# A change to a kernel

A Trainium2 kernel in raw Bass. Each change is traced through the code before it is run; then its result is given, and at the end why.

## The inputs

From the reference program:

~~~python
kernel_name = 'mk_gnn_resnorm_d2_gnn_r8_173e5e'
~~~

The reference program's inputs, by name, type and shape:

~~~text
x: float32 [6250, 128]
src: int32 [200000]
dst: int32 [200000]
L0_gnn_W1: float32 [128, 128]
L0_gnn_b1: float32 [128]
L0_gnn_W2: float32 [256, 128]
L0_gnn_b2: float32 [128]
L0_gnn_W3: float32 [128, 128]
L0_gnn_b3: float32 [128]
L1_gnn_W1: float32 [128, 128]
L1_gnn_att_src1: float32 [128]
L1_gnn_att_dst1: float32 [128]
L1_gnn_b1: float32 [128]
L1_gnn_W2: float32 [128, 128]
L1_gnn_att_src2: float32 [128]
L1_gnn_att_dst2: float32 [128]
L1_gnn_b2: float32 [128]
~~~

## The kernel

This version passes the check below. Parts that the changes do not touch are left out, as marked.

~~~python
from contextlib import ExitStack
import concourse.bass as bass
from concourse import mybir
from concourse.alu_op_type import AluOpType as ALU
F32 = mybir.dt.float32
I32 = mybir.dt.int32
BF16, U8 = mybir.dt.bfloat16, mybir.dt.uint8
ACT = mybir.ActivationFunctionType
AX_X = mybir.AxisListType.X
P = 128
BIG = 1.0e30
SLOPE = 0.2
# ... lines 13 to 15 left out
        self.sem, self.n = sem, 0
# ... lines 17 to 20 left out
    at, groups = 0, []
# ... lines 22 to 35 left out
def edge_network(nc, t, out):
# ... lines 37 to 43 left out
    W = F + 2
# ... lines 45 to 54 left out
    NT = -(-(L + N) // P)
# ... lines 56 to 74 left out
    TILES, PER = 8, 3
    supers = [(a, min(a + TILES, NT)) for a in range(0, NT, TILES)]
    NS = len(supers)
    LOADS = 7
    HALF = NB // LOADS
    assert HALF * LOADS == NB
    UNITS = NS * NB
    XG = 10
    xgroups = [(c, min(c + XG, L)) for c in range(0, L, XG)]
    NX = len(xgroups)
    QROWS, QUARTERS = 32, 4
    QGROUPS = -(-NX // QUARTERS)
    BAR = 2.0 ** 110
    digit_loads = [(w, q, 0, XG, q * QGROUPS, min((q + 1) * QGROUPS, L // XG)) for w in range(3) for q in range(QUARTERS)]
    digit_loads += [(w, QUARTERS - 1, 0, L % XG, NX - 1, NX) for w in range(3) if L % XG]
    DIGIT_LOADS = 16 * len(digit_loads)
    assert 3 * XG < QROWS and QROWS * QUARTERS == P and NB <= 64
    RINGX, RINGL = 4, 3
    RINGC, RINGA = 3, 3
    CAP = 1.0e30
# ... lines 95 to 101 stand in the diff
    rank_rows = nc.dram_tensor("rank_rows", (2, P * BL), BF16).ap()
    first_ranks = nc.dram_tensor("first_ranks", (1, P * CB), I32).ap()
    Q_table = nc.dram_tensor("Q_table", (NP, F), F32).ap()
    run_max = nc.dram_tensor("run_max", (P * L, F), F32).ap()
    counts = nc.dram_tensor("counts", (NT, P, NB * P), U8).ap()
    low_rows = nc.dram_tensor("low_rows", (1, P * L), BF16).ap()
    digit_planes = nc.dram_tensor("digit_planes", (3, P * L), BF16).ap()
    side_table = nc.dram_tensor("side_table", (NP + P, 2), F32).ap()
    run_tops = nc.dram_tensor("run_tops", (P * BL, 1), F32).ap()
    target_rows = nc.dram_tensor("target_rows", (1, NT * P), F32).ap()
    target_hots = nc.dram_tensor("target_hots", (NT, P, 3, P), F32).ap()
    row_table = nc.dram_tensor("row_table", (2, NT * P), F32).ap()
    run_rows = nc.dram_tensor("run_rows", (NT * P, F + 1), F32).ap()
    with ExitStack() as ctx:
        def sb(name, shape, dt=F32):
            return ctx.enter_context(nc.sbuf_tensor(name, shape, dt))
        def sem(name):
            return ctx.enter_context(nc.semaphore(name))
        def nodes(flat, width):
# ... lines 121 to 148 left out
        before = sb("before", [P, 1], I32)
# ... lines 150 to 184 left out
        windows = sb("windows", [P, NT, 2])
        ones_b = sb("ones_b", [PARTS, P], BF16)
        part_b, part_f, part_rest = sb("part_b", [P, PARTS, TILES], BF16), sb("part_f", [P, TILES, PARTS + 2]), sb("part_rest", [P, 2, TILES])
        slope_src, steep_src = sb("slope_src", [P, NB]), sb("steep_src", [P, NB])
        src_high_b, src_low_b = sb("src_high_b", [P, NB], BF16), sb("src_low_b", [P, NB], BF16)
        ps = [ctx.enter_context(nc.psum_tensor(f"ps{i}", [P, 512], F32)) for i in range(8)]
# ... lines 191 to 207 left out
        at = RINGE * 3 * P
# ... lines 209 to 215 left out
        at = RINGX * XG * P // 2
# ... lines 217 to 224 left out
        FD = TILES * P
        x_rows, y_rows = (work[:, a * FD:(a + 2) * FD].rearrange("p (s e) -> p s e", s=2) for a in (0, 2))
# ... lines 227 to 229 left out
        at = RINGA * FD
# ... lines 231 to 233 left out
        window_hot = ring_b[:, at + 4 * P:at + 4 * P + FD].rearrange("p (k e) -> p k e", e=P)
        last_equal, last_carry = window_hot, x_rows[:, NS % 2, :].rearrange("p (k e) -> p k e", e=P)
        e_last = ring_b[:, at + 4 * P + FD:at + 4 * P + 2 * FD]
        row_stage = digit_of[:, :, :].rearrange("p e r -> p (e r)").bitcast(F32)[0:PARTS + 2, 0:512]
        y_parts = [pair[0:PARTS, 0, 0:FD], digit_a[0:PARTS, 0:FD]]
        def e_slot(u):
            return e_last if u % 4 == 3 else e_first[:, u % 4, :]
        count_ring = ring_a[:, :].bitcast(U8)[:, 0:RINGC * TILES * HALF * P].rearrange(
            "p (s k e) -> p s k e", s=RINGC, k=TILES)
        def sums_of(tau):
            at, j = divmod(tau, TILES)
            bank = (PER * at + j // PER) % BANKS
            return ps[bank][:, (j % PER) * (F + 1):(j % PER + 1) * (F + 1)]
        def in_bank(u):
            return u % NB % 4 == 1
        def banked_until(u):
            return sum(in_bank(x) for x in range(u))
        NZ = banked_until(UNITS)
        NC = UNITS - NZ
        TURNS = 5 * NZ + 1
        def direct_until(u):
            return u - banked_until(u)
        def summed(layer, units):
            return layer * (UNITS + NS) + units + units // NB
        def z_half(u, half):
            i, h = divmod(u, NB)
            n = (supers[i][1] - supers[i][0]) * P
            return slice(half * 512, min(half * 512 + 512, n)), min(512, n - half * 512), 1 + 5 * banked_until(u) + 3 * half
# ... lines 262 to 270 stand in the diff
            first, n = supers[i][0] * P, (supers[i][1] - supers[i][0]) * P
# ... lines 272 to 281 stand in the diff
        flat = t["dst"].rearrange("p l -> (p l)")
        flat_dst = flat.rearrange("(c e) -> c e", e=P)
        quads = [(g, a, min(4, j1 - j0 - a)) for g, (j0, j1) in enumerate(groups) for a in range(0, j1 - j0, 4)]
        NQ = len(quads)
        last_of = {g: i for i, (g, a, n) in enumerate(quads)}
        ROUND = RING * 2
        ROUNDS = sum(n == 4 and j1 - j0 == G for (g, a, n) in quads for j0, j1 in [groups[g]]) // ROUND
        assert RING == 3 and all(groups[g] == (g * G, g * G + G) for g in range(RING * ROUNDS))
        PER_ROUND = RB + 1
        use_round = [0] + [1 + (u - 1) // PER_ROUND for u in range(1, NU)]
        use_quad = [4] + [ROUND * use_round[u] + (u - 1) % PER_ROUND * ROUND // PER_ROUND for u in range(1, NU)]
        assert PER_ROUND % 2 == 0 and use_quad[-1] < NQ - 4 and NT + 1 < ROUNDS
        uses_of = {i: [u for u in range(NU) if use_quad[u] == i] for i in range(NQ)}
        key_quad = [use_quad[key_use[tau]] for tau in range(NT)]
        edges_at = {max(2, key_quad[tau] - 4): tau for tau in range(NT)}
        hots_at = {key_quad[tau] + 4: tau for tau in range(NT)}
        keys_at = {key_quad[tau] + 2: tau for tau in range(NT)}
        assert len(edges_at) == len(keys_at) == len(hots_at) == NT and max(hots_at) < NQ
        in_half = [(g % RING, a // 4) for (g, a, n) in quads]
# ... lines 301 to 305 left out
        def node_value(b, use):
            k0, k1 = batches[b]
            return 16 * (k1 - k0) * use
        q_parts = [(0, 12), (12, 24), (24, 36), (36, 44), (44, NB)]
        quads7 = [[(c0, min(4, k1 - c0)) for c0 in range(k0, k1, 4)] for k0, k1 in batches]
        triples7 = [[(c0, min(3, k1 - c0)) for c0 in range(k0, k1, 3)] for k0, k1 in batches]
        assert all(len(q) == 2 and len(tr) == 3 for q, tr in zip(quads7, triples7))
        dve = Tally(sem("dve"))
        cf_loaded, lf_loaded, w_loaded = sem("cf_loaded"), sem("lf_loaded"), sem("w_loaded")
        x_loaded = [sem(f"x_loaded{b}") for b in range(B)]
        chunks_loaded, srcT_loaded, src_loaded, firsts_loaded = (
            sem(n) for n in ("chunks_loaded", "srcT_loaded", "src_loaded", "firsts_loaded"))
        node_rows = [sem(f"nodes{b}") for b in range(B)]
        q_landed = [[sem(f"q_slot{i}_half{h}") for h in range(2)] for i in range(RING)]
        w_landed = [[sem(f"w_slot{i}_half{h}") for h in range(2)] for i in range(RING)]
        b_landed = [sem(f"b_slot{i}") for i in range(RINGB)]
        edges_landed = [sem(f"edge_slot{i}") for i in range(RINGE)]
        low_landed = [sem(f"low_slot{i}") for i in range(RINGX)]
# ... lines 324 to 330 stand in the diff
        counts_stored = [sem(f"count_tile{i}") for i in range(2)]
        low_stored, sides_zeroed, sides_stored, tops_stored, out_stored = (
            sem(n) for n in ("low_stored", "sides_zeroed", "sides_stored", "tops_stored", "out_stored"))
        runs_stored = [sem(f"run_rows{i}") for i in range(2)]
        consts_made, blanks_made = (
            sem(n) for n in ("consts_made", "blanks_made"))
        hist_hot, hist_done, cnt_made, counted, rows_made = (
            sem(n) for n in ("hist_hot", "hist_done", "cnt_made", "counted", "rows_made"))
        total_made, total_summed, pair_made, folded = (
            sem(n) for n in ("total_made", "total_summed", "pair_made", "folded"))
        x_turning, x_turned, h_made, h_biased = (sem(n) for n in ("x_turning", "x_turned", "h_made", "h_biased"))
        pq_made, p_added, q_copied = sem("pq_made"), sem("p_added"), sem("q_copied")
        rows_counted, ends_made, starts_made = (sem(n) for n in ("rows_counted", "ends_made", "starts_made"))
        path_made, link_spread, src_listed = (sem(n) for n in ("path_made", "link_spread", "src_listed"))
        digits_blank, digits_landed = sem("digits_blank"), sem("digits_landed")
        att_turned, att_t_copied, att_made, att_copied = (
            sem(n) for n in ("att_turned", "att_t_copied", "att_made", "att_copied"))
        onto_made, placed, relued, multiplied, scan_done, turned_back, evacuated = (
# ... lines 349 to 356 left out
        sides_made, sides_turned, sides_copied, window_spread, window_copied = (
            sem(n) for n in ("sides_made", "sides_turned", "sides_copied", "window_spread", "window_copied"))
        exped, weighed, masked, unit_summed = (sem(n) for n in ("exped", "weighed", "masked", "unit_summed"))
        window_split, bank_turned = sem("window_split"), sem("bank_turned")
        hots_made, hots_stored, last_landed = sem("hots_made"), sem("hots_stored"), sem("last_landed")
        same_landed = [sem(f"same_slot{i}") for i in range(2)]
        sums_copied, run_summed, runs_copied = (sem(n) for n in ("sums_copied", "run_summed", "runs_copied"))
        own_scored, own_exped, end_weighed, own_scaled, out_summed = (
            sem(n) for n in ("own_scored", "own_exped", "end_weighed", "own_scaled", "out_summed"))
        def sync_program(sync):
# ... lines 367 to 424 left out
            for layer in range(2):
# ... lines 426 to 429 left out
                def load_low(g):
# ... lines 431 to 437 left out
                    sync.dma_start(low_ring[:, g % RINGX, 0:(c1 - c0) * P],
                                   low_rows[:, c0 * P:c1 * P].to_broadcast([P, (c1 - c0) * P])).then_inc(low_landed[g % RINGX], 16)
                def load_digits():
                    sync.wait_ge(digits_blank, layer + 1)
                    for w, quarter, j0, j1, g0, g1 in digit_loads:
                        row, n = quarter * QROWS + w * XG + j0, g1 - g0
                        plane = digit_planes[w, :]
                        if j1 == XG:
                            piece = plane[g0 * XG * P:g1 * XG * P].rearrange("(g j e) -> j g e", j=XG, e=P)[j0:j1, :, :]
                        else:
                            piece = plane[g0 * XG * P:(g0 * XG + j1) * P].rearrange("(g j e) -> j g e", g=1, e=P)
                        at = (g0 - quarter * QGROUPS) * P
                        sync.dma_start(digit_rows[row:row + j1 - j0, at:at + n * P].rearrange("p (g e) -> p g e", e=P), piece).then_inc(
# ... lines 451 to 458 left out
                def load_counts(q):
                    a, e = supers[q // LOADS]
# ... lines 461 to 472 left out
                def load_windows_of(i):
                    a, e = supers[i]
                    for tau in range(a, e, 2):
# ... lines 476 to 478 left out
                        for k in range(2):
                            sync.dma_start(windows[:, tau + k, :], side_table[bass.ds(at[k], P), :]).then_inc(windows_landed[i % 2], 16)
# ... lines 481 to 494 left out
                for q in range(RINGC + 2, NS * LOADS):
                    if q == RINGC + 2:
                        load_windows_of(1)
                    elif q > LOADS and q % LOADS == 2 and q // LOADS + 1 < NS:
# ... lines 499 to 510 left out
        def pool_program(pool):
# ... lines 512 to 536 left out
            def gather_q(g):
                j0, j1 = groups[g]
                for j in range(j0, j1):
                    half, first = divmod(j - j0, 4)
                    if g >= RING and first == 0:
                        pool.wait_ge(placed, quad_of[g - RING, 4 * half] + 1)
                    pool.indirect_dma_start(
                        out=q_ring[:, g % RING, j - j0, :], out_offset=None, in_=Q_table,
                        in_offset=bass.IndirectOffsetOnAxis(ap=srcT_i[:, j:j + 1], axis=0)).then_inc(q_landed[g % RING][half], 16)
# ... lines 546 to 571 left out
            for layer in range(2):
# ... lines 573 to 581 left out
                for tau in range(NT):
                    pool.wait_ge(runs_copied, layer * NT + tau + 1)
# ... lines 584 to 593 left out
        def scalar_program(scalar):
# ... lines 595 to 610 left out
            scalar.dma_start(P_compact.rearrange("(p c l) f -> p c (l f)", p=P, c=WINDOWS // P // 2),
                             zero_wide[:, :].unsqueeze(1).to_broadcast([P, WINDOWS // P // 2, 2 * F])).then_inc(compact_zeroed, 16)
            scalar.dma_start(side_table[NP:NP + P, :].rearrange("(c e) a -> c (e a)", c=1), zero_wide[0:1, 0:2 * P]).then_inc(sides_zeroed, 16)
            for q, k0 in enumerate(range(0, NB, 4)):
                n = min(4, NB - k0) * P
                scalar.wait_ge(x_turning, q + 1)
                scalar.activation(turned[:, k0 * P:k0 * P + n], ps[6 + q % 2][:, 0:n], ACT.Copy).then_inc(x_turned, 1)
# ... lines 618 to 622 left out
            for q, k0 in enumerate(range(0, NB, 2)):
# ... lines 624 to 627 left out
                scalar.activation(q_stage[:, k0:k0 + n, :], both[:, :, 1, :], ACT.Copy).then_inc(q_copied, 1)
# ... lines 629 to 647 left out
            def evacuate(i):
# ... lines 649 to 652 left out
                scalar.activation(o_ring[:, g % RINGO, a:a + n, :],
                                  ps[4 + i % 2][:, 0:n * P].rearrange("p (c f) -> p c f", f=F), ACT.Copy).then_inc(evacuated, 1)
            def load_ranks(g):
# ... lines 656 to 659 left out
                scalar.dma_start(b_ring[:, g % RINGB, :, 0:(j1 - j0) * P],
                                 rank_rows[:, j0 * P:j1 * P].unsqueeze(0).to_broadcast([P, 2, (j1 - j0) * P])).then_inc(b_landed[g % RINGB], 16)
# ... lines 662 to 666 left out
            def read_bank(u):
                kind, tau, b = uses[u]
                bank = ps[6 + u % 2]
                scalar.wait_ge(bank_filled, u + 1)
                if kind == "key":
# ... lines 672 to 674 left out
                    scalar.activation(low_key[:, tau % 2, :], bank[:, 0:P], ACT.Copy).then_inc(bank_read, 1)
# ... lines 676 to 679 left out
                scalar.activation(count_tile[:, tau % 2, :, r0:r1],
                                  bank[:, 0:(r1 - r0) * NB].rearrange("p (r h) -> p h r", h=NB), ACT.Copy).then_inc(bank_read, 1)
# ... lines 682 to 685 left out
            def load_edges(tau):
# ... lines 687 to 697 left out
                scalar.dma_start(target_ring[:, slot, :], target_rows[:, tau * P:(tau + 1) * P].to_broadcast([P, P])).then_inc(
# ... lines 699 to 753 left out
            def copy_turned(pc, function):
                for q, (c0, n) in enumerate(quads7[pc % B]):
                    scalar.wait_ge(proj_turned, 2 * pc + q + 1)
                    scalar.activation(turned1[:, c0 * P:(c0 + n) * P], ps[6 + q][:, 0:n * P], function).then_inc(proj_copied, 1)
            def copy_projected(pc):
                for q, (c0, n) in enumerate(triples7[pc % B]):
                    blk = projected(pc, q)[:, 0:n * W].rearrange("p (k f) -> p k f", f=W)
                    scalar.wait_ge(proj_att, 3 * pc + q + 1)
                    scalar.activation(tab[:, c0:c0 + n, 0:F], blk[:, :, 0:F], ACT.Copy).then_inc(proj_tab, 1)
            scalar.wait_ge(scan_done, NQ)
            scalar.wait_ge(ones_made, 1)
            for b in range(B + 3):
                if b >= 3:
                    copy_projected(b - 3)
                if 2 <= b < B + 2:
                    copy_turned(b - 2, ACT.Copy)
                if 1 <= b < B + 1:
                    normalise(*batches[b - 1], b - 1)
                if b < B:
# ... lines 773 to 785 stand in the diff
                    scalar.wait_ge(weighed, layer * NC + direct_until(u + 1))
                    scalar.activation(e_slot(u)[:, 0:n], e_slot(u)[:, 0:n], ACT.Exp, bias=slope_src[:, h:h + 1]).then_inc(exped, 1)
                def load_hots(i):
                    a, e = supers[i]
                    if i:
                        scalar.wait_ge(window_spread, spreads(layer, i))
                    scalar.dma_start(window_hot[:, 0:e - a, :], target_hots[a:e, :, 2, :].rearrange("k p e -> p k e")).then_inc(targets_landed, 16)
                def load_same(tau):
                    scalar.dma_start(same_ring[:, tau % 2, :, :], target_hots[tau, :, 0:2, :]).then_inc(same_landed[tau % 2], 16)
                def load_last():
                    scalar.wait_ge(window_spread, spreads(layer, NS))
# ... lines 797 to 816 stand in the diff
                        scalar.dma_start(rows[:, i % 2, c:c + n], row_table[a:a + 1, at:at + n].to_broadcast([P, n])).then_inc(rows_landed, 16)
                def begin_bank(u, half):
                    i, h = divmod(u, NB)
                    columns, n, turns = z_half(u, half)
                    if half == 0:
                        scalar.wait_ge(window_split, 2 * (layer * NS + i) + 2)
                    scalar.wait_ge(bank_turned, layer * TURNS + turns)
                    if half == 0 and banked_until(u):
                        scalar.wait_ge(exped, unit0 + max(x for x in range(u) if in_bank(x)) + 1)
                    scalar.activation(ps[ZBANK][:, 0:n], r_rows[:, i % 2, columns], ACT.Relu, bias=steep_src[:, h:h + 1]).then_inc(bank_turned, 1)
                def exponents_of_bank(u, half):
                    i, h = divmod(u, NB)
                    columns, n, turns = z_half(u, half)
                    if half == 0 and (layer or u >= 4):
                        scalar.wait_ge(masked, unit0 + max(u - 3, 0))
                    scalar.wait_ge(bank_turned, layer * TURNS + turns + 2)
                    one = scalar.activation(e_slot(u)[:, columns], ps[ZBANK][:, 0:n], ACT.Exp, bias=slope_src[:, h:h + 1])
                    one.then_inc(exped if half else bank_turned, 1)
                def copy_sums(tau):
                    if tau % TILES < PER:
                        scalar.wait_ge(unit_summed, summed(layer, (tau // TILES + 1) * NB) - 1)
                    else:
                        scalar.wait_ge(unit_summed, summed(layer, (tau // TILES + 1) * NB))
                    if layer or tau >= 3:
                        scalar.wait_ge(run_summed, tile0 + max(tau - 2, 0))
                    scalar.activation(sums_sb[:, tau % 3, 0:F + 1], sums_of(tau), ACT.Copy).then_inc(sums_copied, 1)
                def copy_runs(tau):
                    scalar.wait_ge(run_summed, tile0 + tau + 1)
                    uses_before = layer * len(range(tau % 2, NT, 2)) + tau // 2
                    if uses_before:
                        scalar.wait_ge(runs_stored[tau % 2], 16 * uses_before)
                    scalar.activation(runs_sb[:, tau % 2, 0:F + 1], ps[7][:, P:P + F + 1], ACT.Copy).then_inc(runs_copied, 1)
                scalar.wait_ge(scores_split, layer + 1)
                if layer == 0:
                    scalar.wait_ge(hots_stored, 16 * NT)
# ... lines 852 to 859 stand in the diff
                        begin_bank(1, 0)
                        exponents_of_bank(1, 0)
                        begin_bank(1, 1)
                    if u + 2 < UNITS and in_bank(u + 2):
                        begin_bank(u + 2, 0)
                    if not in_bank(u):
                        exponents(u)
                    if u + 2 < UNITS and in_bank(u + 2):
                        exponents_of_bank(u + 2, 0)
                        begin_bank(u + 2, 1)
                    if u + 1 < UNITS and in_bank(u + 1):
                        exponents_of_bank(u + 1, 1)
                    if i and h == 1:
                        for tau in range(supers[i - 1][0], supers[i - 1][0] + PER):
                            copy_sums(tau)
                    if rows_at(i + 1, h) == 0:
                        load_hots(i + 1)
                    if rows_at(i + 1, h) == 8:
                        copy_parts(i + 1, 0)
                    if rows_at(i + 1, h) == 12:
                        load_rows(i + 1, 0)
                        copy_parts(i + 1, 1)
                    if rows_at(i + 1, h) == 16:
                        load_rows(i + 1, 1)
# ... lines 884 to 887 left out
                    if i == NS - 1 and h == LAST_AT:
# ... lines 889 to 899 left out
                def scale_own(b):
                    scalar.wait_ge(end_weighed, WEIGH_LAST * layer + (1 if b < B - 1 else 2))
                    for k in range(*batches[b]):
                        scalar.activation(tab[:, k, 0:F], tab[:, k, 0:F], ACT.Copy, scale=two[:, 1, k:k + 1]).then_inc(own_scaled, 1)
# ... lines 904 to 923 left out
        def vector_program(vector):
# ... lines 925 to 932 left out
            vector.tensor_tensor(hot_high, digit_row[:, 0:NB].unsqueeze(1).to_broadcast([P, CB, NB]),
                                 cf_f[:, 1, :].unsqueeze(2).to_broadcast([P, CB, NB]), ALU.is_equal).then_inc(hist_hot, 1)
            vector.tensor_tensor(hot_low, digit_row[:, :].unsqueeze(1).to_broadcast([P, CB, P]),
                                 cf_f[:, 0, :].unsqueeze(2).to_broadcast([P, CB, P]), ALU.is_equal).then_inc(hist_hot, 1)
# ... lines 937 to 955 left out
            vector.tensor_copy(column_of[:, :, :], digit_row[:, 0:NB].unsqueeze(2).to_broadcast([P, NB, ROWS])).then_inc(dve.up(), 1)
            vector.tensor_copy(digit_of[:, :, :], digit_row[:, :].unsqueeze(2).to_broadcast([P, P, ROWS])).then_inc(dve.up(), 1)
# ... lines 958 to 963 left out
            def count_rows(b):
                k0, k1 = batches[b]
                vector.wait_ge(node_rows[b], node_value(b, 1))
                for a, e in short(k0, k1):
                    vector.tensor_tensor(below[:, a:e, :], dst_rows[:, a:e, :],
                                         next_n[:, a:e].unsqueeze(2).to_broadcast([P, e - a, P]), ALU.is_lt).then_inc(dve.up(), 1)
# ... lines 970 to 982 left out
            for a, e in spans:
                vector.tensor_tensor_scan(rank[:, a:e], ones[:, 0:1].to_broadcast([P, e - a]), fresh[:, a:e],
# ... lines 985 to 993 left out
            vector.tensor_tensor(pair[:, 0, :].rearrange("p (c e) -> p c e", e=P), by_chunk,
                                 first_rank[:, :].unsqueeze(2).to_broadcast([P, CB, P]), ALU.subtract).then_inc(pair_made, 1)
            vector.tensor_scalar(first_rank_i[:, :], first_rank[:, :], total[:, 1:2], -1.0, ALU.add, ALU.add).then_inc(pair_made, 1)
            count_rows(1)
            for q, k0 in enumerate(range(0, NB, 2)):
# ... lines 999 to 1001 left out
                vector.tensor_tensor(p_stage[:, k0:k0 + n, :], both[:, :, 0, :],
                                     bias["b2"][:, :].unsqueeze(1).to_broadcast([P, n, F]), ALU.add).then_inc(p_added, 1)
# ... lines 1004 to 1037 left out
            for which, (low, high, n) in enumerate(((lf_low, lf_high, NB), (v_low, v_high, NT))):
                vector.tensor_tensor(low, digit_row[:, :].unsqueeze(1).to_broadcast([P, CB, P]),
                                     lf_f[:, which, 0, :].unsqueeze(2).to_broadcast([P, CB, P]), ALU.is_equal).then_inc(hist_hot, 1)
                vector.tensor_tensor(high, digit_row[:, 0:n].unsqueeze(1).to_broadcast([P, CB, n]),
                                     lf_f[:, which, 1, :].unsqueeze(2).to_broadcast([P, CB, n]), ALU.is_equal).then_inc(hist_hot, 1)
# ... lines 1043 to 1086 left out
            def list_digits(step):
# ... lines 1088 to 1093 left out
                elif step == 7:
                    vector.wait_ge(dve.sem, dve.n)
                elif step != 6:
# ... lines 1097 to 1141 left out
            def high_keys(tau):
                bank = ps[6 + key_use[tau] % 2]
                vector.wait_ge(bank_filled, key_use[tau] + 1)
                vector.scalar_tensor_tensor(out=high_key[:, tau % 2, :], in0=target_ring[:, tau % RINGE, :], scalar=-64.0,
                                            in1=bank[:, P:2 * P], op0=ALU.mult, op1=ALU.add).then_inc(decoded, 1)
            def hots_of(tau):
# ... lines 1148 to 1152 left out
                vector.scalar_tensor_tensor(out=hot_stage[:, 1, :], in0=targets, scalar=v["target"][:, max(tau - 1, 0):max(tau - 1, 0) + 1],
                                            in1=last_col[:, 0:1].to_broadcast([P, P]), op0=ALU.is_equal, op1=ALU.mult)
                vector.tensor_scalar(hot_stage[:, 2, :], targets, window_col[:, tau:tau + 1], None, ALU.is_equal).then_inc(hots_made, 1)
            def one_hots(tau, b):
# ... lines 1157 to 1163 left out
                vector.tensor_tensor(hot_rows[:, slot, :, 0:r1 - r0], digit_of[:, :, 0:r1 - r0],
                                     low_key[:, tau % 2, r0:r1].unsqueeze(1).to_broadcast([P, P, r1 - r0]), ALU.is_equal)
                vector.tensor_tensor(hot_cols[:, slot, :, 0:r1 - r0], column_of[:, :, 0:r1 - r0],
                                     high_key[:, tau % 2, r0:r1].unsqueeze(1).to_broadcast([P, NB, r1 - r0]), ALU.is_equal).then_inc(hot_made, 1)
# ... lines 1168 to 1205 left out
            def by_columns(h_row):
                return h_row.unsqueeze(2).to_broadcast([P, NB, XG])
            def by_digits(j_row):
                return j_row.unsqueeze(1).to_broadcast([P, NB, XG])
# ... lines 1210 to 1267 left out
            for layer in range(2):
                unit0, tile0 = layer * UNITS, layer * NT
# ... lines 1270 to 1355 left out
                copy_sides(0)
                def split_window(i):
                    first, n = supers[i][0], supers[i][1] - supers[i][0]
                    column = windows[:, first:first + n, 1]
                    vector.wait_ge(windows_landed[i % 2], windows_value(layer, i))
                    if layer or i:
                        vector.wait_ge(window_spread, spreads(layer, i))
                    for a in range(PARTS):
                        rest = part_rest[:, a - 1, 0:n] if a else column
                        vector.tensor_copy(part_b[:, a, 0:n], rest).then_inc(dve.up(), 1)
                        vector.wait_ge(dve.sem, dve.n)
                        one = vector.tensor_copy(part_f[:, 0:n, a], part_b[:, a, 0:n])
                        if a == 0:
                            vector.tensor_copy(part_f[:, 0:n, PARTS:PARTS + 2], windows[:, first:first + n, :])
                        if a + 1 < PARTS:
                            vector.tensor_tensor(part_rest[:, a, 0:n], rest, part_b[:, a, 0:n], ALU.subtract).then_inc(dve.up(), 1)
                            vector.wait_ge(dve.sem, dve.n)
                    one.then_inc(window_split, 1)
# ... lines 1374 to 1381 stand in the diff
                def weigh(u):
                    i, h = divmod(u, NB)
                    n = (supers[i][1] - supers[i][0]) * P
                    if in_bank(u):
                        return
                    if u >= 4:
                        vector.wait_ge(masked, unit0 + u - 3)
                    vector.scalar_tensor_tensor(out=e_slot(u)[:, 0:n], in0=x_rows[:, i % 2, 0:n], scalar=steep_src[:, h:h + 1],
                                                in1=y_rows[:, i % 2, 0:n], op0=ALU.add, op1=ALU.max).then_inc(weighed, 1)
                def mask(u):
                    i, h = divmod(u, NB)
                    q, c = i * LOADS + h // HALF, h % HALF
                    k = supers[i][1] - supers[i][0]
                    n = k * P
                    vector.wait_ge(counts_landed[q % RINGC], counts_value[layer * NS * LOADS + q])
                    vector.wait_ge(exped, unit0 + u + 1)
                    if layer or u >= RINGA:
                        vector.wait_ge(unit_summed, summed(layer, max(u - RINGA + 1, 0)))
# ... lines 1400 to 1409 left out
                counts_value = totals([q % RINGC for q in range(NS * LOADS)] * 2, [16] * (2 * NS * LOADS))
# ... lines 1411 to 1414 left out
                for u in range(UNITS):
# ... lines 1416 to 1425 left out
                    if i + 1 < NS and h == SPREAD_AT:
# ... lines 1427 to 1431 left out
                for b, (k0, k1) in enumerate(batches):
# ... lines 1433 to 1440 left out
                    if layer == 0:
                        for a, e in short(k0, k1):
                            left = vector.tensor_tensor(E1[:, a:e, 0:F], E1[:, a:e, 0:F],
                                                        bias["c1"][:, :].unsqueeze(1).to_broadcast([P, e - a, F]), ALU.add)
# ... lines 1445 to 1468 left out
        def tensor_program(tensor):
# ... lines 1470 to 1516 left out
            def spread(column, bank):
                return tensor.matmul(bank, lhsT=column.to_broadcast([P, P]), rhs=ident[:, :], start=True, stop=True)
# ... lines 1519 to 1529 left out
            tensor.matmul(ps[1][:, 256:256 + NT], lhsT=ident[:, 0:1].to_broadcast([P, P]), rhs=v["s0"][:, :], start=True, stop=True).then_inc(link_spread, 1)
# ... lines 1531 to 1538 left out
            def place(i, count=int, groups_done=int):
# ... lines 1540 to 1545 left out
                for c in range(n):
                    piece = ps[i % 2][:, c * P:(c + 1) * P]
                    tensor.matmul(piece, lhsT=q_ring[:, g % RING, a + c, :], rhs=ident[:, :], start=True, stop=False, is_transpose=True)
                    m = tensor.matmul(piece, lhsT=w_ring[:, g % RING, a + c, :], rhs=onto[:, i % 3, c * P:(c + 1) * P],
# ... lines 1550 to 1568 left out
            def fill_bank(u, use=int, batch=int, tile=int):
                kind, tau, b = uses[u]
                bank = ps[6 + u % 2]
                if u >= 2:
                    tensor.wait_ge(bank_read, use(u - 1))
                if kind == "key":
                    tensor.wait_ge(decoded, tile(2 * tau + 1))
                    tensor.matmul(bank[:, 0:P], lhsT=key_f[:, 0, :], rhs=place_of[:, :], start=True, stop=True)
                    tensor.matmul(bank[:, P:2 * P], lhsT=key_f[:, 1, :], rhs=place_of[:, :], start=True, stop=True).then_inc(bank_filled, 1)
# ... lines 1578 to 1580 left out
                for k in range(r1 - r0):
                    m = tensor.matmul(bank[:, k * NB:(k + 1) * NB], lhsT=hot_rows[:, hot_slot[b], :, k],
# ... lines 1583 to 1612 left out
            def project(pc, source):
# ... lines 1614 to 1620 left out
                for q, (c0, n) in enumerate(triples7[pc % B]):
                    if pc >= 2:
                        tensor.wait_ge(proj_tab, 3 * (pc - 2) + q + 1)
                    for i in range(n):
                        piece = projected(pc, q)[:, i * W:(i + 1) * W]
                        if pc >= B:
                            tensor.matmul(piece, lhsT=ident[:, 0:1].to_broadcast([P, P]), rhs=bias["c2"][:, :], start=True, stop=False)
                        m = tensor.matmul(piece, lhsT=turned1[:, (c0 + i) * P:(c0 + i + 1) * P], rhs=conv_w[pc // B][:, :],
# ... lines 1629 to 1635 left out
            for layer in range(2):
                unit0, tile0 = layer * UNITS, layer * NT
# ... lines 1638 to 1640 left out
                for g, (c0, c1) in enumerate(xgroups):
                    at, bank = layer * NX + g, ps[g % 3]
# ... lines 1643 to 1647 left out
                    tensor.matmul(bank[:, 0:NB * XG], lhsT=digit_rows[rows, col * P:(col + 1) * P], rhs=digit_coef[rows, :],
                                  start=True, stop=False, skip_group_check=True)
                    columns = bank[:, 0:NB * XG].rearrange("p (h j) -> p h j", j=XG)
                    for c in range(c1 - c0):
                        edges = low_hot[:, g % RINGL, c * P:(c + 1) * P]
                        tensor.matmul(columns[:, :, c], lhsT=edges, rhs=src_high_b[:, :], start=False, stop=False, skip_group_check=True)
                        m = tensor.matmul(columns[:, :, c], lhsT=edges, rhs=src_low_b[:, :], start=False, stop=True, skip_group_check=True)
                    m.then_inc(picked, 1)
                tensor.wait_ge(topped, (layer + 1) * NX)
                tensor.wait_ge(proj_copied, 2 * B * (layer + 1))
                by_piece = tops[:, :].rearrange("e (p k) -> e k p", k=CB)
                for c in range(4):
                    for k in range(4 * c, min(4 * c + 4, CB)):
                        m = tensor.transpose(ps[4 + c][:, (k - 4 * c) * P:(k - 4 * c + 1) * P], by_piece[:, k, :], ident[:, :])
                    m.then_inc(tops_turned, 1)
                tensor.wait_ge(tail_made, 2 * layer + 1)
                spread(run_top[:, BL - 1:BL], ps[3][:, 0:P]).then_inc(tail_spread, 1)
                tensor.wait_ge(tail_made, 2 * layer + 2)
                tensor.transpose(ps[3][:, 0:P], r["shifted"][:, :], ident[:, :]).then_inc(tail_spread, 1)
                def turn_sides(part):
                    k0, k1 = node_parts[part]
                    tensor.wait_ge(sides_made, 2 * (2 * layer + part + 1))
                    for a in range(2):
# ... lines 1671 to 1702 stand in the diff
                    i, h = divmod(u, NB)
                    a, e = supers[i]
                    tensor.wait_ge(masked, unit0 + u + 1)
                    if h == 0 and i >= 2:
                        tensor.wait_ge(sums_copied, tile0 + supers[i - 2][1])
                    for tau in range(a, e):
                        if h == 0 and i and tau - a == 2 * PER:
                            tensor.wait_ge(sums_copied, tile0 + supers[i - 1][0] + PER)
                        m = tensor.matmul(sums_of(tau), lhsT=a_ring[:, u % RINGA, (tau - a) * P:(tau - a + 1) * P], rhs=tab[:, h, 0:F + 1],
                                          start=(h == 0 and (tau - a) % PER == 0), stop=(h == NB - 1), skip_group_check=True)
                        if h == NB - 1 and tau - a == PER - 1:
                            m.then_inc(unit_summed, 1)
                    m.then_inc(unit_summed, 1)
                def add_to_bank(u, half):
                    i = u // NB
                    columns, n, turns = z_half(u, half)
                    tensor.wait_ge(bank_turned, layer * TURNS + turns + 1)
                    tensor.matmul(ps[ZBANK][:, 0:n], lhsT=ones_b[:, :], rhs=y_parts[i % 2][:, columns], start=False, stop=True,
                                  skip_group_check=True).then_inc(bank_turned, 1)
                def sum_runs(tau):
                    if tau < LAST:
                        equal, carried = same_ring[:, tau % 2, 0, :], same_ring[:, tau % 2, 1, :]
                        tensor.wait_ge(same_landed[tau % 2], 16 * (layer * (LAST // 2) + tau // 2 + 1))
                    else:
                        equal, carried = last_equal[:, tau - LAST, :], last_carry[:, tau - LAST, :]
                        tensor.wait_ge(last_landed, 32 * (layer + 1))
                    if tile0 + tau:
                        tensor.wait_ge(runs_copied, tile0 + tau)
                    tensor.wait_ge(sums_copied, tile0 + tau + 1)
                    m = tensor.matmul(ps[7][:, P:P + F + 1], lhsT=equal, rhs=sums_sb[:, tau % 3, 0:F + 1],
                                      start=True, stop=(tau == 0))
                    if tau:
# ... lines 1735 to 1742 stand in the diff
                for u in range(1, 4):
                    if in_bank(u):
                        add_to_bank(u, 0)
                        if u < 3:
                            add_to_bank(u, 1)
                for u in range(UNITS):
                    i, h = divmod(u, NB)
                    add_unit(u)
                    if u + 4 < UNITS and in_bank(u + 4):
                        add_to_bank(u + 4, 0)
                    if u + 3 < UNITS and in_bank(u + 3):
                        add_to_bank(u + 3, 1)
                    if u == REST_AT + 1:
                        turn_sides(1)
                    if rows_at(i + 1, h) in (5, 9):
                        spread_parts(i + 1, rows_at(i + 1, h) // 9)
                    if i and flushed(h, 3) is not None:
                        sum_runs((i - 1) * TILES + flushed(h, 3))
                for tau in range(LAST, NT):
                    sum_runs(tau)
                if layer == 0:
                    tensor.wait_ge(bias_ended, 1)
                    tensor.wait_ge(runs_copied, NT)
# ... lines 1766 to 1802 left out
~~~

## The check

Each version is built for the chip and then run in the instruction-level simulator with its race detector on. The run must end, and the outputs must be finite and agree with the reference within bounds. A version can fail by a data race, a semaphore race, a deadlock, NaN or inf, wrong values, a read of memory that it has not written, or a refusal by the build. The simulator fills memory that was never written with NaN and refuses most reads of bytes that still belong to an earlier tile.

## Change 1, to the kernel above

~~~diff
--- before.py
+++ after.py
@@ -95,7 +95,7 @@
     node_parts = [(0, TILES), (TILES, NB)]
     LAST, LAST_AT, WEIGH_LAST = supers[-1][0], 6, 2
     assert NT - LAST > 4 and LAST % 2 == 0
-    ROUNDS_X, COPIES_X, BANKS, ZBANK, PARTS = 6, 6, 5, 5, 3
+    BANKS, ZBANK, PARTS = 5, 5, 3
     REST_AT, REST_XY_AT, SPREAD_AT = 14, 18, 46
     XY_AT, FLUSH_AT, FLUSH_STEP, ACT_AHEAD = 4, 2, 5, 3
     P_compact = nc.dram_tensor("P_compact", (WINDOWS, F), F32).ap()
@@ -262,9 +262,8 @@
         def projected(pc, q):
             return ps[3 * (pc % 2) + q]
         def spreads(layer, i):
-            return layer * (ROUNDS_X + 2 * (NS - 1)) + (ROUNDS_X + 2 * (i - 1) if i else 0)
-        def copies(layer, i):
-            return layer * (COPIES_X + 2 * (NS - 1)) + (COPIES_X + 2 * (i - 1) if i else 0)
+            return 2 * (layer * NS + i)
+        copies = spreads
         def windows_value(layer, i):
             return 16 * sum(e - a for x in range(layer + 1) for j, (a, e) in enumerate(supers) if j % 2 == i % 2 and (x < layer or j <= i))
         def halves_of(i):
@@ -272,10 +271,9 @@
             return [(c, min(512, n - c), first + c) for c in (0, 512)]
         def rows_at(i, h):
             return h - (REST_XY_AT if i == 1 else XY_AT) if i < NS else None
-        def rounds_of(sb_at):
-            n = supers[sb_at][1] - supers[sb_at][0]
-            return [(what, a, min(a + 4, n)) for what in (0, 1, "parts") for a in (0, 4)]
         assert all(e - a > 4 for a, e in supers)
+        def parts_bank(i, half):
+            return ps[7] if i == 0 and half else ps[6]
         def flushed(h, ahead):
             tile, step = divmod(h - FLUSH_AT - ahead, FLUSH_STEP)
             return tile if step == 0 and 0 <= tile < TILES else None
@@ -324,7 +322,8 @@
         counts_landed = [sem(f"count_slot{i}") for i in range(RINGC)]
         node_tops_landed = [sem(f"node_tops{i}") for i in range(2)]
         windows_landed = [sem(f"windows{i}") for i in range(2)]
-        targets_landed, rows_stored, rows_landed = sem("targets_landed"), sem("rows_stored"), sem("rows_landed")
+        targets_landed, rows_landed = sem("targets_landed"), sem("rows_landed")
+        rows_stored = [sem(f"rows_stored{i}") for i in range(2)]
         tabs_stored, compact_zeroed, p_scattered, ranks_stored = (
             sem(n) for n in ("tabs_stored", "compact_zeroed", "p_scattered", "ranks_stored"))
         o_stored = [sem(f"o_slot{i}") for i in range(RINGO)]
@@ -773,13 +772,6 @@
                     root(slice(*batches[b]), b)
             for layer in range(2):
                 unit0, tile0 = layer * UNITS, layer * NT
-                def copy_round(i, k):
-                    which, a, e = rounds_of(i)[k]
-                    scalar.wait_ge(window_spread, spreads(layer, 0) + k + 1)
-                    if which == "parts":
-                        scalar.activation(y_parts[i % 2][:, a * P:e * P], ps[6][0:PARTS, 0:(e - a) * P], ACT.Copy).then_inc(window_copied, 1)
-                        return
-                    scalar.activation((x_rows, y_rows)[which][:, i % 2, a * P:e * P], ps[6][:, 0:(e - a) * P], ACT.Copy).then_inc(window_copied, 1)
                 def exponents(u):
                     i, h = divmod(u, NB)
                     n = (supers[i][1] - supers[i][0]) * P
@@ -797,20 +789,21 @@
                     scalar.wait_ge(weighed, layer * NC + direct_until((NS - 1) * NB))
                     for a, tiles in enumerate((last_equal, last_carry)):
                         scalar.dma_start(tiles[:, 0:NT - LAST, :], target_hots[LAST:NT, :, a, :].rearrange("k p e -> p k e")).then_inc(last_landed, 16)
-                def stored(i, half):
-                    return 16 * (2 * (layer * (NS - 1) + i - 1) + half + 1)
+                def stored(i):
+                    return 16 * (layer * NS + i + 1)
                 def copy_parts(i, half):
                     c, n, at = halves_of(i)[half]
                     scalar.wait_ge(window_spread, spreads(layer, i) + half + 1)
                     if half == 0 and i >= 2:
                         scalar.wait_ge(bank_turned, layer * TURNS + 1 + 5 * banked_until((i - 1) * NB))
-                    scalar.activation(y_parts[i % 2][:, c:c + n], ps[6][0:PARTS, 0:n], ACT.Copy)
-                    scalar.activation(row_stage[:, 0:n], ps[6][0:PARTS + 2, 0:n], ACT.Copy).then_inc(window_copied, 1)
+                    bank, stage = parts_bank(i, half), e_last[0:PARTS + 2, 0:512] if i == 0 and half else row_stage
+                    scalar.activation(y_parts[i % 2][:, c:c + n], bank[0:PARTS, 0:n], ACT.Copy)
+                    scalar.activation(stage[:, 0:n], bank[0:PARTS + 2, 0:n], ACT.Copy).then_inc(window_copied, 1)
                     scalar.wait_ge(window_copied, copies(layer, i) + half + 1)
-                    scalar.dma_start(row_table[:, at:at + n], row_stage[PARTS:PARTS + 2, 0:n]).then_inc(rows_stored, 16)
+                    scalar.dma_start(row_table[:, at:at + n], stage[PARTS:PARTS + 2, 0:n]).then_inc(rows_stored[half], 16)
                 def load_rows(i, half):
                     c, n, at = halves_of(i)[half]
-                    scalar.wait_ge(rows_stored, stored(i, half))
+                    scalar.wait_ge(rows_stored[half], stored(i))
                     if half == 0 and i >= 2:
                         scalar.wait_ge(weighed, layer * NC + direct_until((i - 1) * NB))
                     for a, rows in enumerate((x_rows, y_rows)):
@@ -852,8 +845,10 @@
                 load_hots(0)
                 for tau in range(2):
                     load_same(tau)
-                for k in range(ROUNDS_X):
-                    copy_round(0, k)
+                for half in range(2):
+                    copy_parts(0, half)
+                for half in range(2):
+                    load_rows(0, half)
                 for u in range(UNITS):
                     i, h = divmod(u, NB)
                     if u == 0:
@@ -1374,8 +1369,7 @@
                 def split_rows(i):
                     n = (supers[i][1] - supers[i][0]) * P
                     vector.wait_ge(window_copied, copies(layer, i + 1))
-                    if i:
-                        vector.wait_ge(rows_landed, 16 * 4 * (layer * (NS - 1) + i))
+                    vector.wait_ge(rows_landed, 16 * 4 * (layer * NS + i + 1))
                     if layer or i >= 2:
                         vector.wait_ge(bank_turned, layer * TURNS + 5 * banked_until(max(i - 1, 0) * NB))
                     vector.tensor_tensor(r_rows[:, i % 2, 0:n], x_rows[:, i % 2, 0:n], y_rows[:, i % 2, 0:n], ALU.subtract).then_inc(window_split, 1)
@@ -1671,32 +1665,17 @@
                         m = tensor.transpose(ps[3][0:k1 - k0, a * P:(a + 1) * P], sides[:, a, k0:k1], ident[:, :])
                     m.then_inc(sides_turned, 1)
                 turn_sides(0)
-                def spread_round(i, k):
-                    what, a, e = rounds_of(i)[k]
-                    first, at = supers[i][0], layer * NS + i
-                    if at or k:
-                        tensor.wait_ge(window_copied, copies(layer, 0) + k)
-                    if k == 4:
-                        tensor.wait_ge(window_split, 2 * at + 1)
-                    if k == 0:
-                        tensor.wait_ge(targets_landed, 16 * (at + 1))
-                        tensor.wait_ge(windows_landed[i % 2], windows_value(layer, i))
-                    for j in range(a, e):
-                        piece = ps[6][:, (j - a) * P:(j - a + 1) * P]
-                        if what == "parts":
-                            m = tensor.matmul(piece[0:PARTS + 2, :], lhsT=part_f[:, j, :],
-                                              rhs=window_hot[:, j, :], start=True, stop=True)
-                        else:
-                            m = tensor.matmul(piece, lhsT=windows[:, first + j, what:what + 1].to_broadcast([P, P]),
-                                              rhs=window_hot[:, j, :], start=True, stop=True)
-                    m.then_inc(window_spread, 1)
                 def spread_parts(i, half):
                     c, n, at = halves_of(i)[half]
                     tensor.wait_ge(targets_landed, 16 * (layer * NS + i + 1))
                     tensor.wait_ge(window_split, 2 * (layer * NS + i) + 1)
-                    tensor.wait_ge(window_copied, copies(layer, i) + half)
+                    if i:
+                        tensor.wait_ge(window_copied, copies(layer, i) + half)
+                    elif layer:
+                        tensor.wait_ge(window_copied, copies(layer, 0))
+                        tensor.wait_ge(runs_copied, tile0)
                     for j in range(n // P):
-                        m = tensor.matmul(ps[6][0:PARTS + 2, j * P:(j + 1) * P], lhsT=part_f[:, c // P + j, :],
+                        m = tensor.matmul(parts_bank(i, half)[0:PARTS + 2, j * P:(j + 1) * P], lhsT=part_f[:, c // P + j, :],
                                           rhs=window_hot[:, c // P + j, :], start=True, stop=True)
                     m.then_inc(window_spread, 1)
                 def add_unit(u):
@@ -1735,8 +1714,8 @@
                         m = tensor.matmul(ps[7][:, P:P + F + 1], lhsT=carried, rhs=runs_sb[:, 1 - tau % 2, 0:F + 1],
                                           start=False, stop=True)
                     m.then_inc(run_summed, 1)
-                for k in range(ROUNDS_X):
-                    spread_round(0, k)
+                for half in range(2):
+                    spread_parts(0, half)
                 tensor.wait_ge(window_split, 2 * layer * NS + 2)
                 tensor.matmul(ps[ZBANK][:, :], lhsT=ones_b[:, :], rhs=y_parts[0][:, 0:512], start=True, stop=True,
                               skip_group_check=True).then_inc(bank_turned, 1)
~~~

### Trace

1. The diff in order.
- Constants: `ROUNDS_X` and `COPIES_X` go.
- `spreads(layer, i)` becomes `2 * (layer * NS + i)`, and `copies = spreads`.
- `rounds_of` goes. `parts_bank(i, half)` gives ps[7] for (0, 1) and ps[6] otherwise.
- `rows_stored` becomes two semaphores, one per half.
- `copy_round` goes. `copy_parts` takes a bank and a stage, with `e_last[0:5, 0:512]` for (0, 1). `stored(i)` becomes `16 * (layer * NS + i + 1)`.
- The scalar prologue runs `copy_parts(0, 0)`, `copy_parts(0, 1)`, `load_rows(0, 0)`, `load_rows(0, 1)`.
- `split_rows` always waits `rows_landed >= 64 * (layer * NS + i + 1)`.
- `spread_round` goes. `spread_parts` gains cases for i = 0, and the tensor prologue calls it twice.

2. Counts on `window_spread` and `window_copied`. Each `spread_parts` and each `copy_parts` increments once, so a super adds 2. Layer 0, super 0 gives 1 and 2; super 1 gives 3 and 4; layer 1, super 0 starts from 2·NS. `copy_parts(0, half)` waits `spreads + half + 1`, which is 1 and then 2. `load_last` waits `spreads(layer, NS)`, which is 2·(layer·NS + NS), the total after the last super of the layer. The counts agree.

3. Could the prologue deadlock? Tensor's `spread_parts(0, 0)` waits `targets_landed` 16·(layer·NS + 1), met by `load_hots(0)`, which scalar issues before it waits on anything from the spread. It then waits `window_split` 2·layer·NS + 1, given by `split_window(0)`. In layer 0 that needs `windows_landed[0]` but no spread. In layer 1 it needs `window_spread` 2·NS, which layer 0 has already given. The position of the `split_window(0)` call is in lines left out. The old k = 4 round needed its increment before the old `split_rows(0)` could pass, so it precedes `split_rows(0)`. Vector then waits in `split_rows(0)` for `window_copied` 2 and `rows_landed` 64, both from scalar's prologue, whose copies and loads wait only on tensor and on scalar's own copies and DMAs. `begin_bank(1, 0)` needs `window_split` 2 and comes after the loads. No cycle.

4. Does ps[7] collide in layer 0? `spread_parts(0, 1)` writes ps[7][0:5, 0:512] with no `window_copied` wait. Earlier contents are `copy_turned` sources, covered by tensor's own wait `proj_copied, 2 * B * (layer + 1)`, and any transposes of `tops` in ps[4 + c]. The reader of those transposes is in lines left out. Scalar's layer code up to the prologue shows no such read, and vector's run tops, `tail_made` and sides follow from them, before `split_window(0)` gives `window_split`. The wait on `window_split` therefore orders that reader.

5. ps[7] afterwards. Scalar reads it in `copy_parts(0, 1)`. The next tensor write is `sum_runs(0)`, which waits `sums_copied, tile0 + tau + 1`. Scalar gives that in `copy_sums(0)`, after `copy_parts(0, 1)` in its FIFO queue. Tensor has also waited `window_split` 2·layer·NS + 2, and `split_rows(0)` gives that only after `window_copied` reaches 2·layer·NS + 2. In layer 1 the previous reader is `copy_runs` of the last tile; `runs_copied, tile0` with tile0 = NT covers it. While tensor writes ps[7], scalar may read ps[6]; these are different banks, which the Trainium skill's PSUM page allows.

6. ps[6]. In layer 1, half 0 waits `copies(1, 0)` = 2·NS, so the last layer 0 copy is finished. `spread_parts(1, 0)` waits 2·(layer·NS + 1), both copies of super 0. Closed.

7. Is `row_stage` overwritten under a store? It holds `digit_of` bytes, last read by `one_hots` on vector in the setup. `copy_parts(0, 0)` waits on a spread that follows `window_split`, much later in vector's order. `copy_parts(0, 1)` uses another stage, so the two stores in flight do not share bytes. `copy_parts(1, 0)` at h = 26 comes after `load_rows(0, 0)` waited for `rows_stored[0]` 16. `copy_parts(1, 1)` at h = 30 follows `load_rows(1, 0)`, which waits for `rows_stored[0]` 32. For layer 1, `load_rows(NS - 1, 1)` has waited for the last layer 0 store. Ordered.

8. `e_last` as a stage. Who touches it next? Unit 3 does: `weigh(3)` has no `masked` wait in layer 0. It reads x_rows and y_rows of super 0 and runs after `split_rows(0)` in vector's order. That wait, `rows_landed` 64, needs both halves loaded, and scalar issues `load_rows(0, 1)` only after `rows_stored[1]` 16. The store's read of `e_last[3:5]` is thus finished. Bank units have u % 4 == 1 inside super 0, so no scalar exponent reaches slot 3 sooner.

9. Who used `e_last` before? In layer 1, layer 0's `mask` reads are vector work that precedes `split_window(0)`; each exponent precedes the `mask` read of its unit, which waits for `exped`. Setup views of `ring_b` overlap in lines left out, but tensor and vector readers precede the `window_spread` that scalar waits for. `window_hot` ends at `at + 4 * P + FD`, exactly where `e_last` starts, so `load_hots(0)` does not meet the stage. It takes 512 of FD = 1024 words, in float32, the type `target_hots` is loaded into in the same ring.

10. `rows_stored[half]`: half 0 in layer 0 goes 16, 32, and so on to 16·NS; layer 1 super 0 asks 16·(NS + 1). One store per semaphore is in flight at a time, since the matching load waits before the next store of that half. This heeds the DMA page's warning about two DMAs sharing a semaphore: the pair issued back to back in the prologue is now on separate ones.

11. `rows_landed` is shared by four loads, but the wait is for all four: 64·(layer·NS + i + 1). Super 1's loads start at h = 30, after scalar passed `begin_bank(1, 0)`, whose `window_split` value proves that the earlier 64 were seen. No ambiguous fill.

12. x_rows, y_rows and `row_table`. Layer 1's `load_rows(0, ·)` has no `weighed` wait. Its store depends on `copy_parts`, on tensor's spread and on vector's `split_window(0)`, after all layer 0 `weigh` reads. `last_carry` in x_rows is read by `sum_runs` on tensor, before that spread. The old rounds wrote these rows at an earlier point. `row_table` super 0 is rewritten in layer 1 after layer 0's loads landed, seen by vector at `split_rows(0)`.

13. Values. `part_f` columns 3 and 4 hold both window values as float32, copied in `split_window` before its last increment. The one-hot matmul puts them on partitions 3 and 4; both halves of super 0 have n = 512, so all of bank[0:5, 0:512] is written. The store takes `stage[3:5]`, and the loads broadcast row 0 to x_rows and row 1 to y_rows. `windows[.., 0]` and `[.., 1]` went the same way in the removed rounds. y_parts[0] takes partitions 0 to 2 of the same bank.

14. part_f reuse: `split_window(1)` waits `spreads(layer, 1)`, both spreads of super 0. The removed tensor wait on `windows_landed` goes with the removed direct read of `windows`.

15. Legality: scalar reads PSUM and writes SBUF from partition 0; DMAs touch only SBUF and DRAM. No new memory is allocated.

16. Weighing. The riskiest new access is the stage in `e_last`, closed by `rows_landed, 16 * 4 * (layer * NS + i + 1)`; next is ps[7], closed by `runs_copied, tile0`. Remaining doubt lies in aliases and uses in lines left out. The forecast is a pass.

Verdict before the run: it passes the check (chance of passing: 88 in 100).

### Result

The version passed the check.

## Why change 1 passed

A near version failed with a semaphore race:

~~~text
SemaphoreRace: Activation (I-20588) waits for semaphore $152 rows_stored >= 16, which can be met by Activation (I-20581) (incremented it to 16) and also by Activation (I-20586) (incremented it to 32): on hardware the wait may pass after either.
~~~

From that version to this one:

~~~diff
--- before.py
+++ after.py
@@ -323,5 +323,6 @@
         node_tops_landed = [sem(f"node_tops{i}") for i in range(2)]
         windows_landed = [sem(f"windows{i}") for i in range(2)]
-        targets_landed, rows_stored, rows_landed = sem("targets_landed"), sem("rows_stored"), sem("rows_landed")
+        targets_landed, rows_landed = sem("targets_landed"), sem("rows_landed")
+        rows_stored = [sem(f"rows_stored{i}") for i in range(2)]
         tabs_stored, compact_zeroed, p_scattered, ranks_stored = (
             sem(n) for n in ("tabs_stored", "compact_zeroed", "p_scattered", "ranks_stored"))
@@ -789,6 +790,6 @@
                     for a, tiles in enumerate((last_equal, last_carry)):
                         scalar.dma_start(tiles[:, 0:NT - LAST, :], target_hots[LAST:NT, :, a, :].rearrange("k p e -> p k e")).then_inc(last_landed, 16)
-                def stored(i, half):
-                    return 16 * (2 * (layer * NS + i) + half + 1)
+                def stored(i):
+                    return 16 * (layer * NS + i + 1)
                 def copy_parts(i, half):
                     c, n, at = halves_of(i)[half]
@@ -800,8 +801,8 @@
                     scalar.activation(stage[:, 0:n], bank[0:PARTS + 2, 0:n], ACT.Copy).then_inc(window_copied, 1)
                     scalar.wait_ge(window_copied, copies(layer, i) + half + 1)
-                    scalar.dma_start(row_table[:, at:at + n], stage[PARTS:PARTS + 2, 0:n]).then_inc(rows_stored, 16)
+                    scalar.dma_start(row_table[:, at:at + n], stage[PARTS:PARTS + 2, 0:n]).then_inc(rows_stored[half], 16)
                 def load_rows(i, half):
                     c, n, at = halves_of(i)[half]
-                    scalar.wait_ge(rows_stored, stored(i, half))
+                    scalar.wait_ge(rows_stored[half], stored(i))
                     if half == 0 and i >= 2:
                         scalar.wait_ge(weighed, layer * NC + direct_until((i - 1) * NB))
~~~

The easiest place to break is the prologue. It runs `copy_parts(0, 0)` and `copy_parts(0, 1)`, issuing two stores to `row_table`, before `load_rows(0, 0)` waits for the first. In the near version both stores raised the single `rows_stored`, and `stored(0, 0)` was 16 in layer 0. Activation's wait for 16 could therefore be met by either store, as the message says: one increment takes it to 16, the other to 32. Taking I-20581 and I-20586 as those two stores is likely.

Here half 0 raises only `rows_stored[0]` and half 1 only `rows_stored[1]`, through `.then_inc(rows_stored[half], 16)`. Both waits ask `stored(i)`, 16 in layer 0. Later supers keep one store per semaphore in flight, since `load_rows(i, half)` waits for its store before `copy_parts(i + 1, half)` issues the next store of that half. The deciding rule is in the message, and the Trainium skill's DMA page states it too: two DMAs in flight on one semaphore can fill each other's count. The old kernel waited on each store before issuing the next: `copy_round` served super 0 with no store, and for later supers a `load_rows` call came between one store and the next.

The second stage in `e_last` is safe because `split_rows(0)` waits `rows_landed` 64 before `weigh(3)`.

The trace in hindsight. The forecast was right. Step 10 decided it: it named the back-to-back prologue stores, their separate semaphores and the skill's warning, which is the near version's fault. Recounted: `stored(0)` is 16 in layer 0, super 1 asks 32, layer 1 super 0 asks 16·(NS + 1), `rows_landed` 64. Step 5 is false in one point, which step 16 repeats: in layer 1 `copy_runs` of the last tile is not the previous reader of ps[7]. The layer 1 projection follows it, with `copy_turned` reading `ps[6 + q]`, and then the transposes of `tops` fill `ps[4 + c]` up to ps[7]. What orders those is tensor's wait `proj_copied, 2 * B * (layer + 1)` and the `window_split` argument of step 4, which holds in layer 1 too; `runs_copied, tile0` alone does not close ps[7]. The verdict is not affected. Step 3's place for `split_window(0)`, step 4's reader of the transposes and step 9's setup users of `ring_b` rested on left-out lines. Step 6 did not name the setup users of ps[6]. The result settles these for the simulator only; a chip run was not run.

To carry over. When a store-then-load pair is hoisted so that two DMA stores are issued before the first is waited on, check that they do not share a semaphore whose lower value is waited for.
